# A change to a kernel

A Trainium2 kernel in raw Bass. Each change is traced through the code before it is run; then its result is given, and at the end why.

## The kernel

This version passes the check below. Parts that the changes do not touch are left out, as marked.

~~~python
import concourse.bass as bass
from concourse import mybir
from contextlib import ExitStack
F32 = mybir.dt.float32
F32R = mybir.dt.float32r
BF16 = mybir.dt.bfloat16
I32 = mybir.dt.int32
ACT = mybir.ActivationFunctionType
ALU = mybir.AluOpType
AX = mybir.AxisListType
P = 128
B, S, D = 8, 256, 256
# ... lines 13 to 15 left out
W = 512
NW = T // W
# ... lines 18 to 27 left out
Q_COL, K_COL = 0, KC * P
CONV_Q, CONV_K = 2 * KC * P, 2 * KC * P + CK * P
WV_COL = CONV_K + CK * P
WO_COL = WV_COL + VC * D
HEAD_COLS = WO_COL + VC * D
PIECES = 4
PIECE = HEAD_COLS // PIECES
PAIRS = HK // 2
STEPS = 2 * NW
AFT_EPS, AFT_FLOOR = 1.1920929e-07, 1e-6
NH, HD = 32, 8
HPG = 32 // HD
NG = NH // HPG
RING2 = 4
FAR = 1e30
GK, GC = 16, 32
NGC = S // GC
GLA_EPS = 1e-5
TRI = S + P
class Layer:
    def __init__(self, J, comb, R, E, act, gated, scale, router):
        self.J, self.comb, self.R, self.E = J, comb, R, E
        self.act, self.gated, self.scale, self.router = act, gated, scale, router
        self.ncomb = comb[1] - comb[0]
        self.cols = (2 if gated else 1) * KC * P + D
        self.softmax = 16 if E == 16 else 8
class Stage:
    def __init__(self, kind, name, before):
        self.kind, self.name = kind, name
        self.f = FFNS[name] if kind == 'ffn' else None
        (self.pieces, self.steps, self.prods, self.ln, self.lnp, self.tr, self.route, self.l0, self.soft, self.xd) = before
FFNS = {
    'L0': Layer(J=L0_E + 1, comb=(1, L0_E + 1), R=L0_E, E=8, act=ACT.Silu, gated=True, scale=0.5, router=0),
    'L1': Layer(J=14, comb=(3, 14), R=L1_E, E=8, act=ACT.Silu, gated=True, scale=0.5, router=1),
    'AFT': Layer(J=L1_DFF // P, comb=(0, 0), R=0, E=0, act=ACT.Silu, gated=True, scale=1.0, router=None),
    'L2': Layer(J=L2_E + L2_SH, comb=(L2_SH, L2_SH + L2_E), R=L2_E, E=16, act=ACT.Gelu, gated=False, scale=0.5, router=2),
    'L3': Layer(J=17, comb=(0, 17), R=L3_E + 1, E=10, act=ACT.Silu, gated=True, scale=0.5, router=3),
}
MAXW = max(_f.J * _f.cols for _f in FFNS.values())
# ... lines 67 to 80 stand in the diff
def build(nc, d, out):
    with ExitStack() as ctx:
        def size_of(shape, dt):
            n = 2 if dt == BF16 else 4
            for s in shape[1:]:
                n *= s
            return -(-n // 64) * 64
        class Region:
            def __init__(self, lo, hi):
                self.hi, self.at = hi, lo
            def put(self, name, shape, dt=F32):
                t = nc.alloc_sbuf_tensor_at(name, shape, dt, offset=self.at)
                self.at += size_of(shape, dt)
                assert self.at <= self.hi, (name, self.at - self.hi)
                return t
        main = Region(-(-nc.sbuf_base // 64) * 64, nc.sbuf_usable_end)
        X = main.put('X', [P, NT, D])
        XTH = main.put('XTH', [P, KC, T], F32R)
        XTL = main.put('XTL', [P, KC, T], F32R)
        RAW = main.put('RAW', [P, RAW_SLOTS, RAW_COLS])
        IDZ = main.put('IDZ', [P, S])
        TAB = main.put('TAB', [P, 2, P])
        ID, BLK, ONE = TAB[:, 0, :], TAB[0:112, 1, 0:112], TAB[0:112, 1, 112:113]
        IDB = main.put('IDB', [P, P], BF16)
        CSH = main.put('CSH', [112, len(SHIFTS)], I32)
        RWR = main.put('RWR', [P, 4, KC, 16])
        RWH = main.put('RWH', [P, 4, KC, 16], F32R)
        RWL = main.put('RWL', [P, 4, KC, 16], F32R)
        EB = main.put('EB', [P, 8])
        ORD = main.put('ORD', [P, 16])
        PARTS = main.put('PARTS', [112, 2])
        ST6 = main.put('ST6', [P, NT, 6])
        MV = main.put('MV', [P, NT, 2])
        VE = main.put('VE', [P, 2 * NT])
        SD = main.put('SD', [P, 2 * NT])
        RS = main.put('RS', [P, 2 * NT])
        xn0 = main.at
        XN = main.put('XN', [P, NT, D])
        a0, a1 = main.at, nc.sbuf_usable_end
# ... lines 120 to 123 left out
        SEL = r.put('SEL', [112, 17 * P], BF16)
        HH = r.put('HH', [P, 2, W], F32R)
        HL = r.put('HL', [P, 2, W], F32R)
        LGF = r.put('LGF', [16, W])
# ... lines 128 to 135 left out
        GS = r.put('GS', [P, 2, W])
        HT = r.put('HT', [P, 2, W])
        HF = r.put('HF', [P, 2, W])
# ... lines 139 to 154 left out
        QS = r.put('QS', [P, W])
        KS = r.put('KS', [P, W])
# ... lines 157 to 167 left out
        QG = r.put('QG', [P, W])
        QH = r.put('QH', [P, W], F32R)
        QL = r.put('QL', [P, W], F32R)
        KH = r.put('KH', [P, W], F32R)
        KL = r.put('KL', [P, W], F32R)
        v0 = r.at
        VH = r.put('VH', [P, 2, W // P, D], F32R)
        VL = r.put('VL', [P, 2, W // P, D], F32R)
# ... lines 176 to 243 left out
        bank = [ctx.enter_context(nc.psum_tensor(f'bank{i}', [P, W], F32)) for i in range(8)]
# ... lines 245 to 256 left out
        xn_ready, turned, xt_hi, xt_lo = sem('xn_ready'), sem('turned'), sem('xt_hi'), sem('xt_lo')
        logits, lg_sb, lg_turned, lg_kept = sem('logits'), sem('lg_sb'), sem('lg_turned'), sem('lg_kept')
# ... lines 259 to 265 left out
        up_done, act_done, prod_done, h_done = sem('up_done'), sem('act_done'), sem('prod_done'), sem('h_done')
# ... lines 267 to 293 left out
        pieces = steps = prods = ln = lnp = tr = route = l0 = soft = xd = 0
        for s in STAGES:
            kind, _, name = s.partition(':')
            st = Stage(kind, name, (pieces, steps, prods, ln, lnp, tr, route, l0, soft, xd))
            if kind == 'ffn':
                pieces += st.f.J
                steps += NW * st.f.J
                prods += NW * st.f.ncomb * st.f.gated
                route += st.f.router is not None
                l0 += name == 'L0'
                soft += name in ('L1', 'L2', 'L3')
                xd += NW
            if name != 'AFT':
                ln += 1
                lnp += 2 if name in AHEAD_LAYERS else 1
                tr += 1
# ... lines 310 to 312 left out
            if kind == 'attn1':
                pieces += KC
                tr += 1
# ... lines 316 to 336 left out
        def xt(k, lo, n):
            return XTH[:, k, bass.ds(lo, n)], XTL[:, k, bass.ds(lo, n)]
        RING = (6, 7, 4, 5)
        HALF = NT // 2
# ... lines 341 to 344 left out
        def ln_moments(tiles):
# ... lines 346 to 348 left out
            part = slice(tiles[0], tiles[-1] + 1)
            nc.vector.tensor_scalar(VE[:, part], MV[:, part, 1], LN_EPS, None, ALU.add).then_inc(ln_var, 1)
        def ln_deviations(dve, tiles, before):
            dve.wait_ge(ln_sd, before + 1)
            part = slice(tiles[0], tiles[-1] + 1)
            step(nc.vector.reciprocal(RS[:, part], SD[:, part]))
        def ln_norm(tiles, dst):
            for t in tiles:
                nc.vector.tensor_scalar(dst(t), X[:, t, :], MV[:, t, 0:1], RS[:, t:t + 1],
                                        ALU.subtract, ALU.mult).then_inc(xn_ready, 1)
# ... lines 359 to 364 left out
        def ln_scalar(act, tiles, before):
            act.wait_ge(ln_var, before + 1)
            part = slice(tiles[0], tiles[-1] + 1)
            nc.scalar.activation(SD[:, part], VE[:, part], ACT.Sqrt).then_inc(ln_sd, 1)
        def turn_pair(o, src, p, slots):
            for k in range(KC):
                for q in range(2):
                    last = nc.tensor.transpose(o[:, (2 * k + q) * P:(2 * k + q + 1) * P],
                                               src[:, (2 * p + q) % slots, k * P:(k + 1) * P], ID)
# ... lines 374 to 378 left out
        def pair_low(dve, o, n, p):
            dve.wait_ge(xt_hi, n * HALF + p + 1)
            part = slice(p * 2 * P, (p + 1) * 2 * P)
            nc.vector.tensor_tensor(XTL[:, :, part], o[:, :].rearrange('p (k t) -> p k t', k=KC), f32(XTH[:, :, part]),
                                    ALU.subtract).then_inc(xt_lo, 1)
        def turn_tensor(pe, n, src, ready, before):
            for p in range(HALF):
                pe.wait_ge(ready, before + 2 * p + 2)
                if p >= len(RING):
                    pe.wait_ge(xt_lo, n * HALF + p - len(RING) + 1)
                turn_pair(bank[RING[p % len(RING)]], src, p, NT)
# ... lines 390 to 395 left out
        def logits_tensor(st, o, s):
            ff = st.f
            for k in range(KC):
                last = mm3(o[0:ff.E, :], (RWH[:, ff.router, k, 0:ff.E], RWL[:, ff.router, k, 0:ff.E]), xt(k, s * W, W),
                           k == 0, k == KC - 1)
            last.then_inc(logits, 1)
        def logits_kept(act, st, o, s):
            act.wait_ge(logits, 4 * st.route + s + 1)
            if st.route or s:
                act.wait_ge(lg_turned, 4 * st.route + s)
            nc.scalar.activation(LGF[0:st.f.E, :], o[0:st.f.E, :], ACT.Copy).then_inc(lg_sb, 1)
        def logits_turned(pe, st, o, s):
            E = st.f.E
            pe.wait_ge(lg_sb, 4 * st.route + s + 1)
# ... lines 410 to 412 left out
        def best_two(lo, hi, E):
# ... lines 414 to 418 left out
            for src, dst in ((le, rk), (cb, cb)):
                step(nc.vector.tensor_reduce(most, src, AX.X, ALU.max))
                step(nc.vector.tensor_tensor(dst, src, wide, ALU.is_ge))
                step(nc.vector.tensor_tensor(dst, dst, order, ALU.mult))
                step(nc.vector.tensor_reduce(most, dst, AX.X, ALU.max))
                step(nc.vector.tensor_tensor(dst, dst, wide, ALU.is_equal))
                if dst is rk:
                    step(nc.vector.scalar_tensor_tensor(cb, rk, -4.0, le, ALU.mult, ALU.add))
            step(nc.vector.tensor_tensor(rk, rk, cb, ALU.add))
        def soft_vector(dve, st, part):
            lo, hi = TILES[part]
            E = st.f.softmax
            dve.wait_ge(lg_kept, 4 * st.soft + (1, 4)[part])
# ... lines 432 to 434 left out
        def soft_scalar(act, st, part):
            lo, hi = TILES[part]
            E = st.f.softmax
            act.wait_ge(soft_in, 2 * st.soft + part + 1)
# ... lines 439 to 441 left out
        def best_vector(dve, st, part):
            lo, hi = TILES[part]
            E = st.f.softmax
            dve.wait_ge(soft_out, 2 * st.soft + part + 1)
# ... lines 446 to 448 left out
            step(nc.vector.tensor_tensor(le, le, SM[:, 1, lo:hi].unsqueeze(2).to_broadcast([P, hi - lo, E]), ALU.mult))
            best_two(lo, hi, E)
        def weigh_vector(dve, st, part):
            lo, hi = TILES[part]
            E, R = st.f.softmax, st.f.R
            cb = CB[:, lo:hi, 0:R]
            step(nc.vector.tensor_tensor(CB[:, lo:hi, 0:E], RK[:, lo:hi, 0:E], LE[:, lo:hi, 0:E], ALU.mult))
            for n in range(2):
                c = C3[:, lo:hi, n * R:(n + 1) * R]
                step(nc.vector.tensor_copy(c, cb))
                step(nc.vector.tensor_tensor(cb, cb, c, ALU.subtract))
            nc.vector.tensor_copy(C3[:, lo:hi, 2 * R:3 * R], cb).then_inc(comb_ready, 1)
        def comb_tensor(pe, st, n):
            lo, hi = COMB_TILES[n]
            rows = 3 * st.f.R
            pe.wait_ge(comb_ready, 2 * st.soft + min(n, 1) + 1)
            if n == 2:
                pe.wait_ge(comb_t, 3 * st.soft + 2)
            o = bank[5][:, :].bitcast(BF16)
            for t in range(lo, hi):
                last = nc.tensor.transpose(o[0:rows, (t - lo) * P:(t - lo + 1) * P], C3[:, t, 0:rows], IDB[:, :])
            last.then_inc(comb_turned, 1)
        def comb_scalar(act, st, n):
            lo, hi = COMB_TILES[n]
            rows = 3 * st.f.R
            act.wait_ge(comb_turned, 3 * st.soft + n + 1)
            nc.scalar.activation(CT3[0:rows, lo * P:hi * P], bank[5][:, :].bitcast(BF16)[0:rows, 0:(hi - lo) * P],
                                 ACT.Copy).then_inc(comb_t, 1)
        def route0_tensor(pe, st):
            pe.wait_ge(xt_lo, (st.tr + 1) * HALF)
# ... lines 479 to 501 left out
        def scores0_scalar(act, st):
            for half in range(2):
                act.wait_ge(sct_t, 2 * st.l0 + half + 1)
                for q in range(2):
                    last = nc.scalar.activation(SCT[:, (2 * half + q) * W:(2 * half + q + 1) * W],
                                                bank[4 + q][0:8, :], ACT.Copy)
                last.then_inc(sct_c, 1)
        def route0_vector(dve, st):
            dve.wait_ge(lg_turned, 4 * (st.route + 1))
            nc.vector.tensor_tensor(LG[:, :, 0:8], bank[4][:, 0:NT * 16].rearrange('p (t e) -> p t e', e=16)[:, :, 0:8],
                                    EB[:, :].unsqueeze(1).to_broadcast([P, NT, 8]), ALU.add).then_inc(l0_in, 1)
            dve.wait_ge(l0_out, st.l0 + 1)
            best_two(0, NT, L0_E)
            le, rk, cb = (t[:, :, 0:L0_E] for t in (LE, RK, CB))
            step(nc.vector.tensor_tensor(cb, le, rk, ALU.mult))
            step(nc.vector.tensor_scalar(rk, rk, 1.0, None, ALU.subtract))
            nc.vector.memset(CB[:, :, L0_E:8], -1.0)
            nc.vector.tensor_tensor(cb, cb, rk, ALU.add).then_inc(l0_score, 1)
        def search0_vector(dve, st, n):
            if n == 0:
                dve.wait_ge(score_in, 16 * L0_E * (st.l0 + 1))
                step(nc.vector.memset(LO[:, :], 0))
            step(nc.vector.tensor_tensor(CAND[:, :], LO[:, :], CSH[:, n:n + 1], ALU.bitwise_or))
            step(nc.vector.tensor_scalar(SG[:, :], SC[:, :], f32(CAND[:, :]), None, ALU.is_ge, ALU.add,
                                         accum_out=CNT[:, :]))
            nc.vector.tensor_scalar(FLG[:, :], CNT[:, :], float(L0_CAP), None, ALU.is_ge).then_inc(flags, 1)
            dve.wait_ge(nflags, len(SHIFTS) * st.l0 + n + 1)
            step(nc.vector.tensor_scalar(NF[:, :], bank[4][0:112, 0:1], 1.0, 1.0, ALU.max, ALU.subtract))
            step(nc.vector.tensor_scalar(INC[:, :], NF[:, :], float(1 << SHIFTS[n]), None, ALU.mult))
            step(nc.vector.tensor_tensor(LO[:, :], LO[:, :], INC[:, :], ALU.bitwise_or))
        def keep0_vector(dve, st):
            least = f32(LO[:, :])
            step(nc.vector.tensor_scalar(SG[:, :], SC[:, :], least, None, ALU.is_gt, ALU.add, accum_out=CNT[:, :]))
            step(nc.vector.tensor_scalar(CNT[:, :], CNT[:, :], -1.0, float(L0_CAP), ALU.mult, ALU.add))
            step(nc.vector.tensor_tensor(SG[:, :], SG[:, :], SC[:, :], ALU.mult))
            step(nc.vector.tensor_scalar(SC[:, :], SC[:, :], least, None, ALU.is_equal))
            step(nc.vector.tensor_tensor_scan(SQ[:, :], ONE.to_broadcast([112, T]), SC[:, :], 0.0, ALU.mult, ALU.add))
            step(nc.vector.scalar_tensor_tensor(SQ[:, :], SQ[:, :], CNT[:, :], SC[:, :], ALU.is_le, ALU.mult))
            step(nc.vector.scalar_tensor_tensor(SG[:, :], SQ[:, :], least, SG[:, :], ALU.mult, ALU.add))
            for n in range(2):
                step(nc.vector.tensor_copy(CT0[:, :], SG[:, :]))
                step(nc.vector.scalar_tensor_tensor(SG[:, :], CT0[:, :], PARTS[:, n:n + 1], SG[:, :], ALU.mult, ALU.add))
# ... lines 544 to 549 stand in the diff
            for m in range(2 if ff.gated else 1):
                for k in range(KC):
                    if before is not None and m == ff.gated and k == KC - 1:
                        pe.wait_ge(h_done, before + j)
                    col = j * ff.cols + (m * KC + k) * P
                    last = mm3(bank[2 * m + a][:, :], (WH[:, col:col + P], WL[:, col:col + P]), xt(k, tok, W), k == 0, k == KC - 1)
            return last
        def down_tensor(st, j, a, first, final):
            col = j * st.f.cols + st.f.cols - D
            for u in range(W // P):
                hid = slice(u * P, (u + 1) * P)
                last = mm3(bank[6 + u // 2][:, (u % 2) * D:(u % 2 + 1) * D],
                           (HH[:, a, hid], HL[:, a, hid]), (WH[:, col:col + D], WL[:, col:col + D]),
                           first and u % 2 == 0, final and u % 2 == 1)
            last.then_inc(down_done, 1)
        def round_tensor(pe, st, i, j0, steps, ahead):
            ff = st.f
            tok = at(nc.tensor, i, W, 0)
# ... lines 568 to 574 stand in the diff
                        pe.wait_ge(sel_in, 16 * (st.route + 1))
                        if st.name == 'L0':
                            pe.wait_ge(l0_comb, st.l0 + 1)
                        else:
# ... lines 579 to 585 stand in the diff
                    pe.wait_ge(h_ready, before + j)
                    down_tensor(st, j - 1, (j - 1) % 2, j - 1 == j0, False)
            pe.wait_ge(h_ready, before + ff.J)
            down_tensor(st, ff.J - 1, (ff.J - 1) % 2, ff.J - 1 == j0, True)
        def round_scalar(act, st, i, j0, steps, ahead):
            ff = st.f
            before = at(nc.scalar, i, ff.J - j0, steps - j0)
            for j in range(j0, ff.J):
# ... lines 594 to 604 stand in the diff
            prods = at(nc.vector, i, ff.ncomb, st.prods)
            for j in range(j0, ff.J):
                a = j % 2
                ahead(j, 0)
                weighted = ff.comb[0] <= j < ff.comb[1]
                dve.wait_ge(act_done, before + (j + 1))
                src = GS
                if ff.gated and weighted:
                    nc.vector.tensor_tensor(HT[:, a, :], GS[:, a, :], bank[2 + a][:, :], ALU.mult).then_inc(prod_done, 1)
# ... lines 614 to 629 stand in the diff
            for q in range(2):
                x = X[:, bass.ds(tile + 2 * q, 2), :]
                last = nc.vector.scalar_tensor_tensor(x, bank[6 + q][:, :].rearrange('p (t d) -> p t d', t=2),
                                                      st.f.scale, x, ALU.mult, ALU.add)
            return last
        def nothing(j, place):
            pass
        def rounds(eng, one_round, st, ahead):
            if st.name in AHEAD_LAYERS:
                one_round(eng, st, 0, 0, st.steps, ahead)
                with eng.Fori(1, NW) as i:
                    one_round(eng, st, i, 0, st.steps, nothing)
            elif st.name == 'L0':
                with eng.Fori(0, NW) as i:
                    one_round(eng, st, i, 1, st.steps + NW, nothing)
            else:
                with eng.Fori(0, NW) as i:
                    one_round(eng, st, i, 0, st.steps, nothing)
        def ffn_tensor(pe, st):
            tr, lead = st.tr * HALF, st.f.comb[0]
            def turn(p):
# ... lines 651 to 662 stand in the diff
                    comb_tensor(pe, st, 0)
                for what, n in AHEAD.get((j, place), ()):
# ... lines 665 to 675 stand in the diff
            if st.name == 'L0':
                turn_tensor(pe, st.tr, XN, xn_ready, st.ln * NT)
                route0_tensor(pe, st)
                def up(n):
                    up_tensor(pe, st, 0, n % 2, n * W).then_inc(up_done, 1)
                def down(n):
                    pe.wait_ge(h_ready, st.steps + n + 1)
                    if n:
                        pe.wait_ge(shared_done, NW * st.l0 + n)
                    down_tensor(st, 0, n % 2, True, True)
                pe.wait_ge(lg_sb, 4 * (st.route + 1))
                up(0)
                scores0_tensor(pe, st)
                up(1)
                for n in range(len(SHIFTS)):
                    if n < NW:
                        down(n)
                    count0_tensor(pe, st, n)
                    if n + 2 < NW:
                        up(n + 2)
            elif st.name == 'AFT':
                pe.wait_ge(xt_lo, tr)
            else:
                pe.wait_ge(consts, 3)
                for p in range(2):
                    turn(p)
                pe.wait_ge(xt_lo, tr + 2)
                logits_tensor(st, bank[5], 0)
                logits_turned(pe, st, bank[5][:, 0:64], 0)
                if not lead:
                    comb_tensor(pe, st, 0)
            rounds(pe, round_tensor, st, ahead)
        def ffn_scalar(act, st):
            lead = st.f.comb[0]
            def kept(s):
                act.wait_ge(lg_turned, 4 * st.route + s + 1)
                nc.scalar.activation(LG[:, 4 * s:4 * s + 4, 0:st.f.E], bank[5][:, 0:64].rearrange('p (t e) -> p t e', e=16)[:, :, 0:st.f.E],
                                     ACT.Copy).then_inc(lg_kept, 1)
            def ahead(j, place):
                if j == lead and lead and place == 0:
                    comb_scalar(act, st, 0)
                for what, n in AHEAD.get((j, place), ()):
                    if what == 'moments':
                        ln_scalar(act, range(*TILES[1]), st.lnp + 1)
                    if what == 'turn':
                        pair_high(act, bank[5], st.tr, n)
                    if what == 'logits':
                        logits_kept(act, st, bank[5], n)
                    if what == 'turn_logits':
                        kept(n)
                    if what == 'soft' and (n or lead):
                        soft_scalar(act, st, n)
                    if what == 'turn_comb':
                        comb_scalar(act, st, n)
            if st.name == 'L0':
                ln_scalar(act, range(NT), st.lnp)
                turn_scalar(act, st.tr)
                route0_scalar(act, st)
                for n in range(NW):
                    act.wait_ge(up_done, st.steps + n + 1)
                    nc.scalar.activation(GS[:, n % 2, :], bank[n % 2][:, :], ACT.Silu).then_inc(act_done, 1)
                    if n == 0:
                        scores0_scalar(act, st)
                    if n >= 2:
                        act.wait_ge(down_done, st.steps + n - 1)
                    act.wait_ge(h_done, st.steps + n + 1)
                    nc.scalar.activation(HH[:, n % 2, :], HF[:, n % 2, :], ACT.Copy).then_inc(hh_done, 1)
            elif st.name != 'AFT':
                ln_scalar(act, range(*TILES[0]), st.lnp)
                for p in range(2):
                    pair_high(act, bank[6 + p], st.tr, p)
                logits_kept(act, st, bank[5], 0)
                kept(0)
                if not lead:
                    soft_scalar(act, st, 0)
                    comb_scalar(act, st, 0)
            rounds(act, round_scalar, st, ahead)
        def ffn_vector(dve, st):
            lead = st.f.comb[0]
            def norm(s):
                if s > 1:
                    dve.wait_ge(turned, st.tr * HALF + 2 * s)
                ln_norm(range(4 * s, 4 * s + 4), lambda t: XNR[:, t % 4, :])
            def ahead(j, place):
                for what, n in AHEAD.get((j, place), ()):
                    if what in HEAD_STEPS and not (n or lead):
                        continue
                    if what == 'soft':
                        soft_vector(dve, st, n)
                    if what == 'best':
                        best_vector(dve, st, n)
                    if what == 'weigh':
                        weigh_vector(dve, st, n)
                    if what == 'moments':
                        ln_moments(range(*TILES[1]))
                    if what == 'norm':
                        if n == 1:
                            ln_deviations(dve, range(*TILES[1]), st.lnp + 1)
# ... lines 774 to 779 stand in the diff
                route0_vector(dve, st)
                def hidden(n):
                    dve.wait_ge(act_done, st.steps + n + 1)
                    nc.vector.tensor_tensor(HF[:, n % 2, :], GS[:, n % 2, :], bank[2 + n % 2][:, :], ALU.mult).then_inc(h_done, 1)
                    if n >= 2:
                        dve.wait_ge(down_done, st.steps + n - 1)
                    dve.wait_ge(hh_done, st.steps + n + 1)
                    nc.vector.tensor_tensor(HL[:, n % 2, :], HF[:, n % 2, :], f32(HH[:, n % 2, :]), ALU.subtract).then_inc(h_ready, 1)
                hidden(0)
                hidden(1)
                for n in range(len(SHIFTS)):
                    if n < NW:
                        dve.wait_ge(down_done, st.steps + n + 1)
                        add_result(st, n * (W // P)).then_inc(shared_done, 1)
                    search0_vector(dve, st, n)
                    if n + 2 < NW:
                        hidden(n + 2)
                keep0_vector(dve, st)
                dve.wait_ge(shared_done, NW * (st.l0 + 1))
            elif st.name != 'AFT':
                first, others = range(*TILES[0]), range(*TILES[1])
                ln_sums(first)
                ln_moments(first)
                ln_deviations(dve, first, st.lnp)
                norm(0)
                for p in range(2):
                    pair_low(dve, bank[6 + p], st.tr, p)
                ln_sums(others)
                if not lead:
                    soft_vector(dve, st, 0)
                    best_vector(dve, st, 0)
                    weigh_vector(dve, st, 0)
            rounds(dve, round_vector, st, ahead)
        def decay0_tensor(pe, st):
            pe.wait_ge(xt_lo, (st.tr + 1) * HALF)
            pe.wait_ge(a_split, 2)
            for n in range(NW):
                for k in range(KC):
                    last = mm3(bank[n][0:2 * HK, :], (WBGH[:, k, :], WBGL[:, k, :]), xt(k, n * W, W), k == 0, k == KC - 1)
# ... lines 819 to 822 left out
        def attn0_tensor(pe, st):
            decay0_tensor(pe, st)
            with pe.Fori(0, PAIRS) as i:
# ... lines 826 to 852 left out
                for s in range(STEPS):
# ... lines 854 to 863 left out
                    for q, col in enumerate((Q_COL, K_COL)):
                        for k in range(KC):
                            last = mm3(bank[q][:, :], weights(hh, col + k * P), xt(k, n * W, W), k == 0, k == KC - 1)
# ... lines 867 to 873 left out
                    for t in range(W // P):
                        for k in range(KC):
                            last = mm3(bank[4 + t // 2][:, (t % 2) * D:(t % 2 + 1) * D], xt(k, n * W + t * P, P),
# ... lines 877 to 888 left out
        def attn0_scalar(act, st):
            act.wait_ge(gates_t, 1)
            for n in range(NW):
                last = nc.scalar.activation(BG[:, n * W:(n + 1) * W], bank[n][0:2 * HK, :], ACT.Sigmoid, bias=BGB[:, :])
# ... lines 893 to 932 left out
        def attn0_vector(dve, st):
# ... lines 934 to 939 left out
            with dve.Fori(0, PAIRS) as i:
# ... lines 941 to 943 left out
                def weigh(s):
                    dve.wait_ge(dec_done, done + (s + 1))
                    dve.wait_ge(sc_done, done + (s + 1))
                    for b in range(2):
                        last = nc.vector.tensor_tensor(PF[:, b, :], bank[6 + b][:, 0:TRI], DEC[:, b, :], ALU.mult)
# ... lines 949 to 952 left out
                def add(s):
                    tile = (s % NW) * (W // P)
# ... lines 955 to 959 left out
                for s in range(STEPS):
# ... lines 961 to 972 left out
                    if s:
                        weigh(s - 1)
                        scores_lo(s - 1)
                    for b in range(2):
                        t0 = n * W + b * S
                        nc.vector.tensor_tensor_scan(DEC[:, b, 0:S], BB[:, hh, t0:t0 + S], IDZ[:, :], 0.0, ALU.mult, ALU.add)
                        last = nc.vector.tensor_tensor_scan(DEC[:, b, S:TRI], BB[:, hh, t0 + P:t0 + S], IDZ[:, 0:P], 0.0,
                                                            ALU.mult, ALU.add)
# ... lines 981 to 988 left out
                    nc.vector.tensor_tensor(QG[:, :], QS[:, :], GB[:, hh, n * W:(n + 1) * W], ALU.mult).then_inc(qg_done, 1)
                    if s:
                        add(s - 1)
                weigh(STEPS - 1)
                scores_lo(STEPS - 1)
                add(STEPS - 1)
        def attn0_pool(pool, st):
            def piece_lo(parity, slot, split):
                part = slice(slot * PIECE, (slot + 1) * PIECE)
                pool.wait_ge(w_hi, split)
                nc.gpsimd.tensor_tensor(HWL[:, parity, part], RAW[:, slot, 0:PIECE], f32(HWH[:, parity, part]),
# ... lines 1000 to 1007 left out
            with pool.Fori(0, PAIRS) as i:
                done = nc.gpsimd.snap(i * STEPS)
                for s in range(STEPS):
                    hh, n = divmod(s, NW)
                    for q, (src, hi, lo) in enumerate(((QG, QH, QL), (KS, KH, KL))):
                        pool.wait_ge(qk_hi, done * 2 + (2 * s + q + 1))
                        nc.gpsimd.tensor_tensor(lo[:, :], src[:, :], f32(hi[:, :]), ALU.subtract).then_inc(qk_ready, 1)
                    piece_lo(1 - hh, n, done + (st.pieces + PIECES * (hh + 1) + n + 1))
                    if n == 0:
                        nxt = nc.gpsimd.snap(i * 2 + (hh + 1))
                        nc.gpsimd.tensor_copy(HBIAS[:, 1 - hh, :].unsqueeze(1), CBIAS[:, bass.ds(nxt, 1), :]).then_inc(bias_in, 1)
        def attn0_sync(sp, st):
# ... lines 1020 to 1031 left out
            with sp.Fori(0, PAIRS) as i:
                for hh in range(2):
                    for q in range(PIECES):
                        sp.wait_ge(w_ready, i * (2 * PIECES) + (st.pieces + PIECES * (hh + 1) + q - RAW_SLOTS + 1))
                        sp.dma_start(RAW[:, q, 0:PIECE],
                                     d['wheads'][bass.ds(i * (2 * PIECES) + (PIECES * (hh + 1) + q), 1), :, :].rearrange('a p c -> p (a c)')
                                     ).then_inc(raw_in[q], 16)
                    sp.wait_ge(pv_done, i * STEPS + (NW * hh + NW))
                    sp.dma_start(BB[:, 1 - hh, :], dgates[bass.ds(i * 2 + (hh + 1), 1), :].to_broadcast([P, T])).then_inc(spread[1 - hh], 16)
                    sp.dma_start(GB[:, 1 - hh, :], dgates[bass.ds(i * 2 + (hh + HK + 1), 1), :].to_broadcast([P, T])).then_inc(spread[1 - hh], 16)
        def attn1_tensor(pe, st):
            turn_tensor(pe, st.tr, XN, rms_ready, 0)
            pe.wait_ge(w_ready, st.pieces + KC)
            pe.wait_ge(xt_lo, (st.tr + 1) * HALF)
# ... lines 1046 to 1067 left out
            turn_tensor(pe, st.tr + 1, XN, y_ready, 0)
        def attn1_scalar(act, st):
# ... lines 1070 to 1074 left out
            turn_scalar(act, st.tr)
# ... lines 1076 to 1099 left out
            turn_scalar(act, st.tr + 1)
        def attn1_vector(dve, st):
            dve.wait_ge(rms_sum, NT)
            nc.vector.tensor_scalar(VE[:, 0:NT], VE[:, 0:NT], 1.0 / D, AFT_EPS, ALU.mult, ALU.add).then_inc(rms_var, 1)
            dve.wait_ge(rms_sd, 1)
            step(nc.vector.reciprocal(RS[:, 0:NT], SD[:, 0:NT]))
            for t in range(NT):
                dve.wait_ge(x_plus, t + 1)
                nc.vector.tensor_scalar(XN[:, t, :], XN[:, t, :], RS[:, t:t + 1], None, ALU.mult).then_inc(rms_ready, 1)
            turn_vector(dve, st.tr)
# ... lines 1110 to 1115 left out
            nc.vector.tensor_scalar(VE[:, :], VE[:, :], 1.0 / D, AFT_EPS, ALU.mult, ALU.add).then_inc(qk_var, 1)
# ... lines 1117 to 1119 left out
            def weigh(t):
                dve.wait_ge(aft_w, t + 1)
                nc.vector.tensor_tensor(WF[:, t % 2, 0:D], WF[:, t % 2, D:2 * D], VS[:, t, :], ALU.mult).then_inc(aft_wv, 1)
            def divide(t):
# ... lines 1124 to 1126 left out
                step(nc.vector.tensor_tensor(NUM[:, :], DEN[:, :], bank[t % 4][:, 0:D], ALU.mult))
                nc.vector.tensor_tensor(XN[:, t, :], NUM[:, :], QKS[:, t, 0:D], ALU.mult).then_inc(y_ready, 1)
            weigh(0)
            weigh(1)
            dve.wait_ge(aft_q, 1)
            for t in range(NT):
                divide(t)
                if t + 2 < NT:
                    weigh(t + 2)
            turn_vector(dve, st.tr + 1)
# ... lines 1137 to 1144 left out
        def attn2_tensor(pe, st):
            def project(b):
                tok = at(nc.tensor, b, S, 0)
                for m in range(3):
                    for c in range(KC):
                        for k in range(KC):
                            col = slice(k * D + c * P, k * D + (c + 1) * P)
                            last = mm3(bank[(0, 1, 6)[m]][:, c * S:(c + 1) * S], (AWH[:, m, col], AWL[:, m, col]), xt(k, tok, S), k == 0, k == KC - 1)
                    last.then_inc(proj_done, 1)
            def heads(b):
# ... lines 1155 to 1164 left out
                def place(g):
# ... lines 1166 to 1169 left out
                    rows = slice(32 * (g % 4), 32 * (g % 4) + 32)
                    for m in range(2):
                        o = bank[g % 2][:, m * S:(m + 1) * S]
                        nc.tensor.matmul(o, REP[rows, 2 * m, :], QKH[rows, m, g // 4, :], start=True, stop=False)
                        last = nc.tensor.matmul(o, REP[rows, 2 * m + 1, :], QKL[rows, m, g // 4, :], start=False, stop=True)
                    last.then_inc(rows_done, 1)
                def scores(h):
                    g, rows = h // HPG, slice(32 * (h % HPG), 32 * (h % HPG) + 32)
# ... lines 1178 to 1186 left out
                    q, k = QKX[rows, g, 0, :], QKX[rows, g, 1, :]
                    nc.tensor.matmul(o[:, 0:P], q[:, 0:P], k[:, 0:P], start=True, stop=True)
                    nc.tensor.matmul(o[:, P:TRI], q[:, P:S], k[:, 0:S], start=True, stop=True).then_inc(s_done, 1)
                def turn(h):
# ... lines 1191 to 1209 left out
                place(0)
                turn_values()
                for n in range(NH + 4):
                    if n % HPG == 1 and n // HPG + 1 < NG:
                        place(n // HPG + 1)
                    if n < NH:
                        scores(n)
                    if 0 <= n - 2 < NH:
                        turn(n - 2)
# ... lines 1219 to 1225 left out
            def output(b):
                pe.wait_ge(o_lo, at(nc.tensor, b, 1, 1))
                for t in range(2):
                    for c in range(KC):
                        part = slice(t * P, (t + 1) * P)
                        last = mm3(bank[5][:, t * D:(t + 1) * D], (OTH[:, c, part], OTL[:, c, part]),
                                   (AWH[:, 3, c * D:(c + 1) * D], AWL[:, 3, c * D:(c + 1) * D]), c == 0, c == KC - 1)
                last.then_inc(o_done, 1)
            pe.wait_ge(xt_lo, (st.tr + 1) * HALF)
# ... lines 1235 to 1243 left out
        def attn2_scalar(act, st):
# ... lines 1245 to 1253 left out
            def heads(b):
# ... lines 1255 to 1257 left out
                def rows(g):
                    act.wait_ge(rows_done, groups + (g + 1))
                    nc.scalar.activation(QKX[:, g, :, :], bank[g % 2][:, :].rearrange('p (m t) -> p m t', m=2), ACT.Copy).then_inc(rows_sb, 1)
                rows(0)
                for n in range(NH):
# ... lines 1263 to 1270 left out
                        if n % HPG == 1 and n // HPG + 1 < NG:
                            rows(n // HPG + 1)
# ... lines 1273 to 1280 left out
        def attn2_vector(dve, st):
# ... lines 1282 to 1287 left out
            def heads(b):
                n0 = at(nc.vector, b, NH, 0)
                one = at(nc.vector, b, 1, 1)
                def mask(h):
                    for n, part in enumerate((slice(0, P), slice(P, TRI))):
                        last = nc.vector.tensor_tensor_reduce(out=SX[:, h % RING2, part], in0=bank[4 + h % 3][:, part], in1=FMASK[:, part],
# ... lines 1294 to 1326 left out
                nc.vector.tensor_tensor(ON[:, :, :], ON[:, :, :], bank[4][:, :].rearrange('p (c t) -> p c t', c=KC),
                                        ALU.mult).then_inc(o_norm, 1)
                dve.wait_ge(o_hi, one)
                nc.vector.tensor_tensor(OTL[:, :, :], ON[:, :, :], f32(OTH[:, :, :]), ALU.subtract).then_inc(o_lo, 1)
            def output(b):
# ... lines 1332 to 1336 left out
                x = X[:, bass.ds(at(nc.vector, b, 2, 0), 2), :]
# ... lines 1338 to 1354 left out
        def attn3_tensor(pe, st):
            pe.wait_ge(xt_lo, (st.tr + 1) * HALF)
# ... lines 1357 to 1374 left out
            with pe.Fori(0, B) as i:
# ... lines 1376 to 1385 left out
                nc.tensor.matmul(bank[5][:, 0:D], AT[:, 0:P], XN[:, bass.ds(tile, 1), :].rearrange('p a d -> p (a d)'), start=True, stop=True)
                nc.tensor.matmul(bank[5][:, D:2 * D], AT[:, P:S], XN[:, bass.ds(tile, 1), :].rearrange('p a d -> p (a d)'), start=True, stop=False)
                nc.tensor.matmul(bank[5][:, D:2 * D], AT[:, S:TRI], XN[:, bass.ds(tile + 1, 1), :].rearrange('p a d -> p (a d)'),
# ... lines 1389 to 1395 left out
                for t in range(2):
                    for c in range(KC):
                        part = slice(t * P, (t + 1) * P)
                        last = mm3(bank[7][:, t * D:(t + 1) * D], (GTH[:, c, part], GTL[:, c, part]),
# ... lines 1400 to 1417 left out
        def attn3_vector(dve, st):
            step(nc.vector.memset(KCH[:, :, :], 0.0))
            dve.wait_ge(ga_sb, 1)
            for c in range(NGC):
                part = slice(c * GC, (c + 1) * GC)
                last = nc.vector.tensor_tensor_scan(CP[:, part], GA[:, part], KCH[:, 0, part], 1.0, ALU.mult, ALU.add)
            step(last)
            step(nc.vector.reciprocal(CI[:, :], CP[:, :]))
            step(nc.vector.tensor_tensor(KD[:, :], GKS[:, :], CI[:, :], ALU.mult))
            dve.wait_ge(gq_sb, 1)
            step(nc.vector.tensor_tensor(QD[:, :], GQ[:, :], CP[:, :], ALU.mult))
            for c in range(NGC):
                if c:
                    step(nc.vector.tensor_scalar(KCH[:, c, 0:c * GC], KCH[:, c - 1, 0:c * GC], CP[:, c * GC - 1:c * GC], None, ALU.mult))
# ... lines 1432 to 1435 left out
            with dve.Fori(0, B) as i:
                one = nc.vector.snap(i + 1)
                tile = nc.vector.snap(i * 2)
                nc.vector.tensor_scalar(QB[:, :], QD[:, :], GMASK[:, bass.ds(i, 1)], None, ALU.mult).then_inc(gqb, 1)
                dve.wait_ge(gs_done, one)
                nc.vector.tensor_tensor(AT[:, :], bank[4][:, 0:TRI], TMASK[:, :], ALU.mult).then_inc(gs_masked, 1)
# ... lines 1442 to 1444 left out
                nc.vector.tensor_copy(OS[:, bass.ds(tile, 2), :], OB[:, :, :])
                dve.wait_ge(gg_done, one)
                xg = XG[:, bass.ds(tile, 2), :]
                nc.vector.tensor_tensor(xg, bank[7][:, :].rearrange('p (t d) -> p t d', t=2), xg, ALU.add).then_inc(gg_sum, 1)
            dve.wait_ge(gg_var, NT)
            step(nc.vector.tensor_scalar(VE[:, 0:NT], VE[:, 0:NT], 1.0 / D, GLA_EPS, ALU.mult, ALU.add))
# ... lines 1451 to 1453 left out
            for t in range(NT):
                step(nc.vector.scalar_tensor_tensor(OS[:, t, :], OS[:, t, :], RS[:, t:t + 1], GG[:, :], ALU.mult, ALU.mult))
                dve.wait_ge(gg_silu, t // 2 + 1)
                step(nc.vector.tensor_tensor(OS[:, t, :], OS[:, t, :], SL[:, t, :], ALU.mult))
# ... lines 1458 to 1472 left out
        def load_pieces(sp, st, src, count, cols):
            for j in range(count):
# ... lines 1475 to 1477 left out
                sp.dma_start(RAW[:, n % RAW_SLOTS, 0:cols], src[j, :, :]).then_inc(raw_in[n % RAW_SLOTS], 16)
# ... lines 1479 to 1523 left out
        def _(pool):
            for st in stages:
# ... lines 1526 to 1537 left out
                if st.kind == 'ffn':
                    rows = 112 if st.name == 'L0' else 3 * st.f.R
                    if rows:
                        pool.dma_start(SEL[0:rows, 0:st.f.ncomb * P], d['sel' + st.name]).then_inc(sel_in, 16)
# ... lines 1542 to 1545 left out
        def _(pe):
            pe.wait_ge(ld_c, 112)
            for st in stages:
                if st.kind == 'ffn':
                    ffn_tensor(pe, st)
                if st.kind in ('attn0', 'attn2', 'attn3'):
                    turn_tensor(pe, st.tr, XN, xn_ready, st.ln * NT)
# ... lines 1553 to 1561 left out
        def _(act):
            for st in stages:
# ... lines 1564 to 1567 left out
                if st.kind in ('attn0', 'attn2', 'attn3'):
                    turn_scalar(act, st.tr)
# ... lines 1570 to 1579 left out
        def _(dve):
# ... lines 1581 to 1586 left out
            for st in stages:
# ... lines 1588 to 1593 left out
                if st.kind in ('attn0', 'attn2', 'attn3'):
                    turn_vector(dve, st.tr)
# ... lines 1596 to 1603 left out
def kernel(**a):
# ... lines 1605 to 1609 left out
    def padded(w, rows):
        return np.concatenate([w, np.zeros((rows - w.shape[0],) + w.shape[1:], w.dtype)])
# ... lines 1612 to 1614 left out
    def selector(rows, width, expert_of):
        s = np.zeros((rows, width), np.float32)
# ... lines 1617 to 1627 left out
    assert FFNS['L1'].comb == ((n - L1_E * L1_I) // P, n // P)
# ... lines 1629 to 1700 left out
~~~

## The check

Each version is built for the chip and then run in the instruction-level simulator with its race detector on. The run must end, and the outputs must be finite and agree with the reference within bounds. A version can fail by a data race, a semaphore race, a deadlock, NaN or inf, wrong values, a read of memory that it has not written, or a refusal by the build. The simulator fills memory that was never written with NaN and refuses most reads of bytes that still belong to an earlier tile. The race detector takes semaphore waits and drains, with what follows from them, as order. Queue order serves between TensorE's matmuls and transposes, except in the row-tile case below; on another engine it does not order a compute instruction's write after an earlier compute instruction's read, whatever the distance. It also counts as data races, when nothing orders them, two engines on one PSUM bank and 32-partition quadrant, reads included; two matmuls from different row tiles of one tiling mode into one bank and quadrant; and two Pool instructions in which different Q7 cores both read or both write the same 16 partitions, the cores being counted from each operand's start partition. A wait on an engine's compute instruction covers its earlier compute instructions. Most reads of SBUF or PSUM bytes last written under another tensor's name are refused, padding included.

## Change 1, to the kernel above

~~~diff
--- before.py
+++ after.py
@@ -67,14 +67,13 @@
 RAW_SLOTS, RAW_COLS = 4, 768
 AHEAD_LAYERS = ('L1', 'L2', 'L3')
 AHEAD = {
-    (0, 1): [('soft', 0)], (1, 1): [('best', 0), ('weigh', 0)], (2, 1): [('moments', 1)],
-    (3, 1): [('norm', 1)], (4, 0): [('turn', 2)], (4, 1): [('turn', 3)],
-    (5, 0): [('norm', 2), ('logits', 1)], (5, 1): [('turn', 4)], (6, 0): [('turn_logits', 1)],
-    (6, 1): [('turn', 5), ('norm', 3)], (7, 0): [('turn', 6)], (7, 1): [('logits', 2)], (8, 0): [('turn_logits', 2)],
-    (8, 1): [('turn', 7)], (9, 0): [('logits', 3)], (9, 1): [('turn_logits', 3)], (10, 0): [('soft', 1)],
-    (10, 1): [('best', 1)], (11, 1): [('weigh', 1)], (13, 0): [('turn_comb', 1)], (13, 1): [('turn_comb', 2)],
+    (0, 2): [('soft', 0)], (1, 2): [('best', 0)], (2, 2): [('moments', 1)], (3, 2): [('norm', 1)],
+    (4, 0): [('turn', 2)], (4, 1): [('turn', 3)], (4, 2): [('norm', 2)], (5, 0): [('logits', 1)], (5, 1): [('turn_logits', 1)],
+    (6, 0): [('turn', 4)], (6, 1): [('turn', 5)], (6, 2): [('norm', 3)], (7, 0): [('logits', 2)], (7, 1): [('turn_logits', 2)],
+    (8, 0): [('turn', 6)], (8, 1): [('turn', 7)], (9, 0): [('logits', 3)], (9, 1): [('turn_logits', 3)], (9, 2): [('soft', 1)],
+    (10, 2): [('best', 1)], (11, 2): [('weigh', 1)], (13, 0): [('turn_comb', 1)], (13, 1): [('turn_comb', 2)],
 }
-HEAD_STEPS = ('soft', 'best', 'weigh')
+HEAD_STEPS = ('soft', 'best')
 TILES = ((0, 4), (4, 16))
 COMB_TILES = ((0, 4), (4, 12), (12, 16))
 STAGES = ['ffn:L0','attn0','ffn:L0','ffn:L1','attn1','ffn:AFT','ffn:L1','ffn:L2','attn2','ffn:L2','ffn:L3','attn3','ffn:L3']
@@ -544,6 +543,10 @@
             nc.vector.tensor_copy(CT0[:, :], SG[:, :]).then_inc(l0_comb, 1)
         def at(eng, b, scale, plus):
             return b * scale + plus if isinstance(b, int) else eng.snap(b * scale + plus)
+        def comb_bank(ff, i, j):
+            if not ff.gated:
+                return bank[2 + j % 2]
+            return bank[4] if isinstance(i, int) else bank[4 + j % 2]
         def up_tensor(pe, st, j, a, tok, before=None):
             ff = st.f
             pe.wait_ge(w_ready, st.pieces + j + 1)
@@ -568,7 +571,7 @@
             before = at(nc.tensor, i, ff.J - j0, steps - j0)
             for j in range(j0, ff.J):
                 ahead(j, 0)
-                reused = ff.comb[0] <= j < ff.comb[1] and (j > j0 or not isinstance(i, int))
+                reused = ff.comb[0] < j < ff.comb[1] and isinstance(i, int) and ff.gated
                 last = up_tensor(pe, st, j, j % 2, tok, before if reused else None)
                 if ff.comb[0] <= j < ff.comb[1]:
                     if j == ff.comb[0]:
@@ -579,7 +582,7 @@
                             pe.wait_ge(comb_t, 3 * st.soft + (1 if isinstance(i, int) else 3))
                     rows, ct = (112, CT0) if st.name == 'L0' else (3 * ff.R, CT3)
                     part = slice((j - ff.comb[0]) * P, (j - ff.comb[0] + 1) * P)
-                    last = nc.tensor.matmul(bank[4][:, :], SEL[0:rows, part], ct[0:rows, bass.ds(tok, W)], start=True, stop=True)
+                    last = nc.tensor.matmul(comb_bank(ff, i, j)[:, :], SEL[0:rows, part], ct[0:rows, bass.ds(tok, W)], start=True, stop=True)
                 last.then_inc(up_done, 1)
                 ahead(j, 1)
                 if j > j0:
@@ -594,11 +597,12 @@
                 ahead(j, 0)
                 act.wait_ge(up_done, before + (j + 1))
                 nc.scalar.activation(GS[:, j % 2, :], bank[j % 2][:, :], ff.act).then_inc(act_done, 1)
+                ahead(j, 1)
                 if j >= j0 + 2:
                     act.wait_ge(down_done, before + (j - 1))
                 act.wait_ge(h_done, before + (j + 1))
                 nc.scalar.activation(HH[:, j % 2, :], HF[:, j % 2, :], ACT.Copy).then_inc(hh_done, 1)
-                ahead(j, 1)
+                ahead(j, 2)
         def round_vector(dve, st, i, j0, steps, ahead):
             ff = st.f
             before = at(nc.vector, i, ff.J - j0, steps - j0)
@@ -614,16 +618,17 @@
                     dve.wait_ge(prod_done, prods + (j - ff.comb[0] + 1))
                     src = HT
                 if weighted:
-                    nc.vector.tensor_tensor(HF[:, a, :], src[:, a, :], bank[4][:, :], ALU.mult).then_inc(h_done, 1)
+                    nc.vector.tensor_tensor(HF[:, a, :], src[:, a, :], comb_bank(ff, i, j)[:, :], ALU.mult).then_inc(h_done, 1)
                 elif ff.gated:
                     nc.vector.tensor_tensor(HF[:, a, :], src[:, a, :], bank[2 + a][:, :], ALU.mult).then_inc(h_done, 1)
                 else:
                     nc.vector.tensor_copy(HF[:, a, :], src[:, a, :]).then_inc(h_done, 1)
+                ahead(j, 1)
                 if j >= j0 + 2:
                     dve.wait_ge(down_done, before + (j - 1))
                 dve.wait_ge(hh_done, before + (j + 1))
                 nc.vector.tensor_tensor(HL[:, a, :], HF[:, a, :], f32(HH[:, a, :]), ALU.subtract).then_inc(h_ready, 1)
-                ahead(j, 1)
+                ahead(j, 2)
             dve.wait_ge(down_done, before + ff.J)
             add_result(st, at(nc.vector, i, W // P, 0)).then_inc(x_done, 1)
         def add_result(st, tile):
@@ -651,12 +656,10 @@
                 pe.wait_ge(xn_ready, st.ln * NT + 2 * p + 2)
                 if p == 2:
                     pe.wait_ge(comb_t, 3 * st.soft + 1)
-                if p in (3, 6):
+                if p in (3, 5, 7):
                     pe.wait_ge(xt_lo, tr + p)
-                if p == 4:
-                    pe.wait_ge(lg_sb, 4 * st.route + 2)
-                if p in (5, 7):
-                    pe.wait_ge(lg_kept, 4 * st.soft + (p - 1) // 2)
+                if p in (4, 6):
+                    pe.wait_ge(lg_kept, 4 * st.soft + p // 2)
                 turn_pair(bank[5] if p >= 2 else bank[6 + p], XNR, p, 4)
             def ahead(j, place):
                 if j == lead and lead and place == 0:
@@ -665,11 +668,9 @@
                     if what == 'turn':
                         turn(n)
                     if what == 'logits':
-                        pe.wait_ge(xt_lo, tr + (4, 7, 8)[n - 1])
+                        pe.wait_ge(xt_lo, tr + 2 * n + 2)
                         logits_tensor(st, bank[5], n)
                     if what == 'turn_logits':
-                        if n == 1:
-                            pe.wait_ge(xt_lo, tr + 5)
                         logits_turned(pe, st, bank[5][:, 0:64], n)
                     if what == 'turn_comb':
                         comb_tensor(pe, st, n)
@@ -774,6 +775,8 @@
                         norm(n)
                     if what == 'turn':
                         pair_low(dve, bank[5], st.tr, n)
+                if j == lead - 1 and place == 2:
+                    weigh_vector(dve, st, 0)
             if st.name == 'L0':
                 ln_vector(dve, st)
                 turn_vector(dve, st.tr)
~~~

### Trace

1. Hunks in order.
 - `AHEAD` is rescheduled over places 0, 1 and 2; `HEAD_STEPS` loses 'weigh'.
 - New `comb_bank`: ungated uses bank 2+j%2, gated round 0 uses bank 4, gated loop rounds use bank 4+j%2.
 - `reused` narrows to gated, integer i and j > comb[0].
 - The SEL matmul writes `comb_bank`.
 - ScalarE: place 1 moves before the `down_done`/`h_done` waits, and place 2 is added at the end. VectorE: `HF` reads `comb_bank`, place 1 moves after `HF`, and place 2 follows `HL`.
 - `turn`: waits on `xt_lo` for p 3, 5, 7 and on `lg_kept` for p 4, 6.
 - `logits` waits `tr + 2*n + 2`; the `tr + 5` wait goes.
 - `weigh_vector(dve, st, 0)` runs at j == lead-1, place 2.

2. Places. TensorE calls only `ahead(j, 0)` and `ahead(j, 1)`. Could a tensor item sit at place 2 and vanish? Place 2 holds only soft, best, moments, norm and weigh, none of which TensorE handles. All turn, logits, turn_logits and turn_comb items are at 0 or 1.

3. Alternating banks without the `h_done` wait. In a loop round, may the SEL matmul of step j overwrite bank 4+j%2 while VectorE still reads it for j-2? In iteration j-1 TensorE runs `pe.wait_ge(h_ready, before + j)` with j-1 substituted, so count before+j-1, meaning step j-2 is finished. `h_ready` is on `HL`, which follows the `HF` read, and a wait on a compute instruction covers earlier compute instructions of that engine. For j=5, steps through 3 are complete and the bank last used at j=3 is free. Across rounds, `pe.wait_ge(h_ready, before + ff.J)` closes the last step. The same wait protects banks 0 to 3.

4. Same-engine hazards after dropping `h_done`. VectorE writes `HF[a]` at j after reading it at j-2. The chain is `h_ready` of j-2, then up(j), `up_done`, `act_done`, then VectorE. `HT[a]` rides on the same chain. Neither used the removed wait.

5. Round 0, gated. Bank 4 is single, so step j must follow step j-1's read. With `reused` true, the wait at m=1, k=KC-1 is `h_done >= before + j`, so step j-1's `HF` is done. At j=comb[0], bank 4 was last used in an earlier stage. For L1 (comb[0]=3), the up products of j=0..2 touch banks 0 to 3 only.

6. Ungated L2. `up_tensor` with m=0 writes banks 0 and 1, so 2 and 3 hold only the combine product. ScalarE reads bank j%2 and VectorE reads bank 2+j%2, so no bank is shared. Reuse is two-deep, as in step 3. Earlier readers of banks 2 and 3 in L1 finish under the final `h_ready`. attn2's users of these banks are partly left out; L2's first TensorE work waits on `xn_ready`, whose data come from the finished X.

7. Bank 5 in loop rounds. L1: the first weighted step is j=3, bank 5, after `comb_t` at 3*soft+3, hence after ScalarE's last read of `turn_comb` 2. L3: j=0 uses bank 4 behind that wait, and j=1 uses bank 5. L0: j=1 uses bank 5 after `l0_comb`; VectorE got there through `score_in`, which needs the SCT copies out of banks 4 and 5.

8. Round 0 bank 5 sequence, TensorE side.
 - (4,0) turn 2: `xn_ready` for 6 tiles; norm 1 at (3,2) gives 8. `comb_t` +1 frees the bank.
 - (4,1) turn 3 waits `xt_lo` tr+3, pairs 0..2.
 - (5,0) logits 1 waits tr+4: pairs 2 and 3 hold tokens 512..1023.
 - (5,1) turn_logits waits `lg_sb` +2, after ScalarE's read of the logits. The deleted tr+5 wait served a pair 4 formerly between them; none is there now.
 - (6,0) turn 4 waits `lg_kept` +2, and `kept(1)` is the second increment. That also implies the removed `lg_sb` wait.
 - (6,1) tr+5; (7,0) tr+6; (8,0) `lg_kept` +3; (8,1) tr+7; (9,0) tr+8.
 Each reuse follows the preceding read.

9. `XNR` slots. norm 2 at (4,2) waits `turned` of 4 pairs, satisfied by turn 3 at (4,1). norm 3 at (6,2) waits 6, given by turn 5 at (6,1). norm 1 has no such wait, but `pair_low` of pairs 0 and 1 passed `xt_hi`, which follows `turned`.

10. Deadlock at (4,1). ScalarE does GS(4), then `pair_high(3)`, then waits `h_done`. VectorE does `HF(4)` with its `h_done` increment, then `pair_low(3)`, which waits `xt_hi`. TensorE's turn 3 needs pair 2 from VectorE (4,0), which needs VectorE's j=3 complete: `down_done` for down(1), issued at j=2. TensorE's `h_ready` wait comes after turn 3. No cycle appears. At (5,0), logits needs pair 3 from VectorE (4,1), which does not depend on up(5).

11. A middle and a late trip. (6,2): `HL(6)` needs down(4), issued at TensorE j=5. (9,2): `soft_vector` wants `lg_kept` +4, from ScalarE (9,1) after GS(9). ScalarE's soft at (9,2) wants `soft_in` from VectorE (9,2), which needs `hh_done` 9, already issued. (13,0): `comb_ready` +2 comes from (11,2), two steps earlier. (13,1): comb 2 waits `comb_t` +2, from ScalarE (13,0). L1 ends at j=13, so every item runs.

12. Moved `weigh` 0. Does it follow best 0 and precede `comb_tensor` 0? L1: lead 3, so (2,2), after best at (1,2), before TensorE (3,0). L2: lead is `L2_SH`, whose value is not printed. Lead 1 would place weigh at (0,2), before best.

13. That case is excluded by the earlier schedule. With lead 1, TensorE at (1,0) would wait for `comb_ready`, produced by VectorE at old (1,1), which itself waits `act_done` of up(1): a deadlock in a version that passes. For lead 2, weigh is at (1,2), and the AHEAD loop runs best before the new `if`. For lead 0, `lead - 1` never matches, and the head already calls `weigh_vector`. Thus one weigh per part.

14. Operand legality and row tiles. Engines keep their memories: VectorE takes one PSUM input in `HF`. The SEL matmul starts at row 0 with a 512-column fp32 output, one bank. Its row tile starts at 0 like the full matmuls of those banks, so no second row tile arises within the ffn stages.

15. Weighing. No fault was found. The riskiest new access is the SEL matmul into alternating bank 4/5 without `h_done`; `pe.wait_ge(h_ready, before + j)` closes it, with `comb_t` (`l0_comb` in L0) closing the first use of bank 5. The unprinted `L2_SH` leaves a small residue. The forecast is that the version will pass.

Verdict before the run: it passes the check (chance of passing: 87 in 100).

### Result

The version passed the check.

## Why change 1 passed

A near version read memory that it had not written, or went out of bounds:

~~~text
RuntimeError: Attempt to read data for sbuf tensor RK_77 (id: 34) accessed memory that's partially uninitialized
~~~

From that version to this one:

~~~diff
--- before.py
+++ after.py
@@ -759,6 +759,4 @@
                 ln_norm(range(4 * s, 4 * s + 4), lambda t: XNR[:, t % 4, :])
             def ahead(j, place):
-                if j == lead - 1 and place == 2:
-                    weigh_vector(dve, st, 0)
                 for what, n in AHEAD.get((j, place), ()):
                     if what in HEAD_STEPS and not (n or lead):
@@ -778,4 +776,6 @@
                     if what == 'turn':
                         pair_low(dve, bank[5], st.tr, n)
+                if j == lead - 1 and place == 2:
+                    weigh_vector(dve, st, 0)
             if st.name == 'L0':
                 ln_vector(dve, st)
~~~

The riskiest spot is `weigh_vector(dve, st, 0)`, taken out of `AHEAD` and tied to `j == lead - 1`. It reads `RK[:, lo:hi, 0:E]`, which `best_two` must have written first. `('best', 0)` sits at `(1, 2)`.

For L1, lead is 3, so weigh runs at place 2 of step 2, one step after best. Where lead is 2, both fall in the same call, and only their order inside `ahead` counts. This version puts `if j == lead - 1 and place == 2:` after the loop over `AHEAD`, so best runs first. Lead 0 never matches; the head calls weigh itself.

The near version differs only in having that `if` ahead of the loop, so weigh preceded best. `L2_SH` is not printed, but the pair of runs points to 2. L1 and L3 are not affected by the order. A lead of 1 would put weigh before best in both versions.

The message says `RK_77` was "partially uninitialized". Likely columns 0 to 7 held ranks of earlier layers, whose softmax width is at most 8, while L2 has width 16 and columns 8 to 15 had never been written. The deciding rule, that never-written memory may as a rule not be read, is the check's and the message's. Chip behaviour was not run.

The trace in hindsight. The forecast was right. Steps 12 and 13 decided it: they asked whether weigh 0 follows best 0 and closed lead 2 with the position of the new `if` after the `AHEAD` loop. The recounts hold: `h_ready` at `before + j - 1` covers steps through j-2, `HL(6)` needs down(4), and `lg_kept` +2 is `kept(1)`.

The two runs together settle the doubt over `L2_SH`, which points to 2. Step 9 rested on left-out lines for `xt_hi` following `turned`, step 7 for the path from the SCT copies to `score_in`, and step 6 for attn2's bank users.

To carry over. When a step is moved from a schedule table into a condition of its own, check for every layer whether it falls in the same call as its producer, and if so which of the two the code issues first.
